# A change to a kernel

A Trainium2 kernel in Tile for eight cores. Each change is traced through the code before it is run; then its result is given, and at the end why.

## The inputs

From the reference program:

~~~python
kernel_name = 'mk_adaln_d1_jaxref_r4_ef538e'
~~~

The reference program's inputs, by name, type and shape, before any split over the cores:

~~~text
L0_attn_hidden_states: bfloat16 [4, 1024, 512]
L0_attn_Wq: bfloat16 [512, 512]
L0_attn_Wk: bfloat16 [512, 512]
L0_attn_Wv: bfloat16 [512, 512]
L0_attn_Wo: bfloat16 [512, 512]
L0_attn_bank_weights: bfloat16 [16, 4]
L0_attn_memories: bfloat16 [4, 16, 32, 32]
L0_attn_memory_norms: bfloat16 [4, 16, 32]
L0_ffn_w_gate: bfloat16 [512, 2048]
L0_ffn_w_up: bfloat16 [512, 2048]
L0_ffn_w_down: bfloat16 [2048, 512]
L0_c: bfloat16 [4, 512]
L0_wmod: bfloat16 [512, 3072]
~~~

## The kernel

This version passes the check below.

~~~python
from concourse import mybir, bass
from concourse.masks import make_identity
from concourse.libnrt import (
    TRN2_NUM_CORES_PER_NODE as NODE,
    PhysicalAddress,
    get_dma_mask_from_physical,
    logical_to_physical_core_id,
)
ET = mybir.EngineType
AF = mybir.ActivationFunctionType
OP = mybir.AluOpType
BF = mybir.dt.bfloat16
F32 = mybir.dt.float32
U16 = mybir.dt.uint16
AX = mybir.AxisListType.X
G = 256
TT = G // 128
NG = 512 // G
def input_shard_spec():
    return {
        "L0_attn_hidden_states": (("core_a", "core_b"), "hbm", None),
        "L0_c": (("core_a", "core_b"), None),
    }
def kernel(tc, ins, outs):
    nc = tc.nc
    V, S, T, P, D = nc.vector, nc.scalar, nc.tensor, nc.gpsimd, nc.sync
    x = ins["L0_attn_hidden_states"]
    out = outs[0][:, :, :].flatten().rearrange("(r p t f) -> r p t f", r=8, p=128, t=4)
    with (
        tc.sbuf_pool(name="const", bufs=1) as cp,
        tc.sbuf_pool(name="work", bufs=2) as wp,
        tc.psum_pool(name="ps", bufs=1) as pp,
    ):
        xs = cp.tile([128, 4, 512], BF, name="xs")
        xv = x[0].rearrange("(p t) f -> p t f", t=4)
        for g in range(NG):
            D.dma_start(out=xs[:, g * TT:(g + 1) * TT], in_=xv[:, g * TT:(g + 1) * TT])
        c4 = cp.tile([4, 128], BF, name="c4")
        D.dma_start(out=c4[:], in_=ins["L0_c"][0].rearrange("(k p) -> k p", p=128))
        mn = cp.tile([64, 32], BF, name="mn")
        P.dma_start(out=mn[:], in_=ins["L0_attn_memory_norms"][:, :, :].rearrange("n h d -> (n h) d"))
        bw = cp.tile([64, 4], BF, name="bw")
        for n in range(4):
            P.dma_start(out=bw[16 * n:16 * n + 16, :], in_=ins["L0_attn_bank_weights"][:, :])
        wq = cp.tile([128, 4, 512], BF, name="wq")
        D.dma_start(out=wq[:], in_=ins["L0_attn_Wq"][:, :].rearrange("(o p) i -> p o i", p=128))
        wmod = cp.tile([128, 4, 3072], BF, name="wmod")
        wmv = ins["L0_wmod"][:, :].rearrange("(k p) f -> p k f", p=128)
        D.dma_start(out=wmod[:, :, 0:1024], in_=wmv[:, :, 0:1024])
        mbd = cp.tile([128, 4, 4, 128], BF, name="mbd")
        P.memset(mbd[:], 0.0)
        memv = ins["L0_attn_memories"][:, :, :, :].rearrange("n (b h) d e -> h d b n e", h=4)
        for h in range(4):
            for b in range(4):
                D.dma_start(out=mbd[32 * h:32 * h + 32, b, :, 32 * h:32 * h + 32], in_=memv[h, :, b])
        wo = cp.tile([128, 4, 512], BF, name="wo")
        D.dma_start(out=wmod[:, :, 1024:1536], in_=wmv[:, :, 1024:1536])
        D.dma_start(out=wo[:], in_=ins["L0_attn_Wo"][:, :].rearrange("(o p) i -> p o i", p=128))
        D.dma_start(out=wmod[:, :, 1536:3072], in_=wmv[:, :, 1536:3072])
        wg = cp.tile([128, 4, 2048], BF, name="wg")
        wu = cp.tile([128, 4, 2048], BF, name="wu")
        wd = cp.tile([128, 4, 4, 512], BF, name="wd")
        for b in range(4):
            for w, nm in ((wg, "L0_ffn_w_gate"), (wu, "L0_ffn_w_up")):
                D.dma_start(out=w[:, :, 512 * b:512 * b + 512],
                            in_=ins[nm][:, :].rearrange("(k p) f -> p k f", p=128)[:, :, 512 * b:512 * b + 512])
        for b in range(4):
            D.dma_start(out=wd[:, b], in_=ins["L0_ffn_w_down"][512 * b:512 * b + 512, :].rearrange("(p j) f -> p j f", j=4))
        ident = cp.tile([128, 128], BF, name="ident")
        make_identity(nc, ident[:])
        sel = cp.tile([64, 16, 4, 32], BF, name="sel")
        V.tensor_copy(sel[:], ident[0:64, 0:64].rearrange("p (q h) -> p q h", h=4).unsqueeze(3).to_broadcast([64, 16, 4, 32]))
        ones = cp.tile([128, 128], BF, name="ones")
        V.memset(ones[:], 1.0)
        epsl = cp.tile([128, 1], F32, name="epsl")
        V.memset(epsl[:], 1e-5)
        cps = pp.tile([128, 4], BF, name="cps", tag="m", bufs=2)
        T.transpose(cps[:], c4[:], ident[0:4, 0:4])
        ce = cp.tile([128, 4], F32, name="ce")
        V.tensor_scalar(ce[:], cps[:], -80.0, None, OP.max)
        S.activation(ce[:], ce[:], AF.Exp, scale=-1.0)
        V.tensor_scalar(ce[:], ce[:], 1.0, None, OP.add)
        V.reciprocal(ce[:], ce[:])
        sc = cp.tile([128, 4], BF, name="sc")
        V.tensor_mul(sc[:], ce[:], cps[:])
        scb = cp.tile([128, 4, 128], BF, name="scb")
        for k in range(4):
            V.tensor_scalar(scb[:, k], ones[:], sc[:, k:k + 1], None, OP.mult)
        mod = cp.tile([128, 20], F32, name="mod")
        def modcols(lo, n):
            ps = pp.tile([128, n], F32, name="mps", tag="m", bufs=2)
            for m in range(n):
                for k in range(4):
                    T.matmul(ps[:, m:m + 1], wmod[:, k, (lo + m) * 128:(lo + m + 1) * 128], sc[:, k:k + 1], start=(k == 0), stop=(k == 3))
            V.tensor_copy(mod[:, lo:lo + n], ps[:])
        modcols(0, 8)
        V.tensor_scalar(mod[:, 4:8], mod[:, 4:8], 1.0, None, OP.add)
        wqT = cp.tile([128, 4, 512], BF, name="wqT")
        for i in range(4):
            ps = pp.tile([128, 4, 128], BF, name="tps", tag="m", bufs=2)
            for o in range(4):
                T.transpose(ps[:, o], wq[:, o, 128 * i:128 * i + 128], ident[:])
            V.tensor_copy(wqT[:, i], ps[:].rearrange("p a b -> p (a b)"))
        m16 = cp.tile([64, 4], F32, name="m16")
        V.tensor_reduce(m16[:], ident[0:64, 0:64].rearrange("p (n h) -> p n h", h=16), axis=AX, op=OP.add)
        m4 = cp.tile([64, 4], F32, name="m4")
        V.tensor_reduce(m4[:], ident[0:64, 0:64].rearrange("p (q h) -> p h q", h=4), axis=AX, op=OP.add)
        bmx = cp.tile([64, 1], F32, name="bmx")
        V.reduce_max(bmx[:], bw[:], axis=AX)
        bex = cp.tile([64, 4], F32, name="bex")
        V.tensor_scalar(bex[:], bw[:], bmx[:], None, OP.subtract)
        S.activation(bex[:], bex[:], AF.Exp)
        bsm = cp.tile([64, 1], F32, name="bsm")
        V.reduce_sum(bsm[:], bex[:], axis=AX)
        V.reciprocal(bsm[:], bsm[:])
        V.tensor_mul(bex[:], bex[:], m16[:])
        wact = cp.tile([64, 1], F32, name="wact")
        V.reduce_sum(wact[:], bex[:], axis=AX)
        V.tensor_mul(wact[:], wact[:], bsm[:])
        rs = cp.tile([64, 1], F32, name="rs")
        V.reduce_sum(rs[:], mn[:], axis=AX)
        g64 = cp.tile([64, 4, 16], F32, name="g64")
        V.tensor_copy(g64[:], m16[:].unsqueeze(2).to_broadcast([64, 4, 16]))
        aps = pp.tile([64, 1], F32, name="aps", tag="m", bufs=2)
        T.matmul(aps[:], g64[:].rearrange("p n h -> p (n h)"), rs[:], start=True, stop=True)
        act = cp.tile([64, 1], F32, name="act")
        V.tensor_scalar(act[:], aps[:], 1e-6, None, OP.is_ge)
        V.tensor_mul(wact[:], wact[:], act[:])
        mnr = cp.tile([64, 4, 32], BF, name="mnr")
        for h in range(4):
            V.tensor_scalar(mnr[:, h], mn[:], m4[:, h:h + 1], None, OP.mult)
        nps = pp.tile([128, 64], BF, name="nps", tag="m", bufs=2)
        T.transpose(nps[:], mnr[:].rearrange("p h d -> p (h d)"), ident[0:64, 0:64])
        nw = cp.tile([128, 4, 4, 4, 4], BF, name="nw")
        V.memset(nw[:], 0.0)
        for b in range(4):
            V.tensor_copy(nw[:, b, :, b, :], nps[:].rearrange("p (n b h) -> p n b h", n=4, b=4)[:, :, b, :])
        def norm_T(src, hT, add, mul):
            mv = wp.tile([128, TT, 2], F32, name="mv")
            for t in range(TT):
                st = wp.tile([128, 6], F32, name="st")
                V.bn_stats(st[:], src[t])
                V.bn_aggr(mv[:, t], st[:])
            rstd = wp.tile([128, TT], F32, name="rstd")
            S.activation(rstd[:], mv[:, :, 1], AF.Ln, bias=epsl[:])
            S.activation(rstd[:], rstd[:], AF.Exp, scale=-0.5)
            ps = pp.tile([128, 4, G], BF, name="hps", tag="m", bufs=2)
            for t in range(TT):
                xn = wp.tile([128, 512], BF, name="xn")
                V.tensor_scalar(xn[:], src[t], mv[:, t, 0:1], rstd[:, t:t + 1], OP.subtract, OP.mult)
                for k in range(4):
                    T.transpose(ps[:, k, 128 * t:128 * t + 128], xn[:, 128 * k:128 * k + 128], ident[:])
            for k in range(4):
                if k % 2:
                    S.activation(hT[:, k], ps[:, k], AF.Identity, bias=mod[:, add + k:add + k + 1], scale=mod[:, mul + k:mul + k + 1])
                else:
                    V.tensor_scalar(hT[:, k], ps[:, k], mod[:, mul + k:mul + k + 1], mod[:, add + k:add + k + 1], OP.mult, OP.add)
        x1 = cp.tile([128, 4, 512], BF, name="x1")
        woT = cp.tile([128, 4, 512], BF, name="woT")
        def prep_wo():
            modcols(8, 4)
            ga = mod[:, 8:12]
            s2 = cp.tile([128, 4], F32, name="s2")
            a2 = cp.tile([128, 4], F32, name="a2")
            V.tensor_scalar(s2[:], ga, 0.0, 0.5, OP.is_ge, OP.subtract)
            V.scalar_tensor_tensor(a2[:], ga, -1.0, ga, OP.mult, OP.max)
            V.scalar_tensor_tensor(ga, a2[:], 0.25, s2[:], OP.max, OP.mult)
            for o in range(4):
                V.tensor_scalar(wo[:, o], wo[:, o], mod[:, 8 + o:9 + o], 2.0, OP.mult, OP.mult)
            for i in range(4):
                ps = pp.tile([128, 4, 128], BF, name="tps", tag="m", bufs=2)
                for o in range(4):
                    T.transpose(ps[:, o], wo[:, o, 128 * i:128 * i + 128], ident[:])
                S.copy(woT[:, i], ps[:].rearrange("p a b -> p (a b)"))
        def attn_a(g):
            hT = wp.tile([128, 4, G], BF, name="hT")
            norm_T([xs[:, g * TT + t] for t in range(TT)], hT, 0, 4)
            sg = wp.tile([128, 4, G], BF, name="sg")
            for o2 in range(2):
                ps = pp.tile([128, 2, G], F32, name="qps", tag="a", bufs=4)
                for o in range(2):
                    for k in range(4):
                        T.matmul(ps[:, o], wqT[:, k, (2 * o2 + o) * 128:(2 * o2 + o + 1) * 128], hT[:, k], start=(k == 0), stop=(k == 3))
                r = wp.tile([128, 2, G], F32, name="r")
                S.activation(r[:], ps[:], AF.Relu, scale=-1.0)
                e = wp.tile([128, 2, G], BF, name="e")
                S.activation(e[:], r[:], AF.Exp, scale=-1.0)
                V.scalar_tensor_tensor(sg[:, 2 * o2:2 * o2 + 2], ps[:], 0.0, e[:], OP.max, OP.add)
            nm = pp.tile([64, G], F32, name="nm", tag="m", bufs=2)
            for b in range(4):
                T.matmul(nm[:], nw[:, b].rearrange("p n b h -> p (n b h)"), sg[:, b], start=(b == 0), stop=(b == 3))
            rc = wp.tile([64, G], F32, name="rc")
            V.tensor_scalar(rc[:], nm[:], 1e-6, None, OP.max)
            S.activation(rc[:], rc[:], AF.Ln)
            S.activation(rc[:], rc[:], AF.Exp, scale=-1.0)
            rb = wp.tile([64, G], BF, name="rb")
            V.tensor_scalar(rb[:], rc[:], wact[:], None, OP.mult)
            return sg, rb
        def attn_b(g, sg, rb):
            cmb = wp.tile([128, 4, G], BF, name="cmb")
            for b in range(4):
                cps_ = pp.tile([128, G], F32, name="cmps", tag="m", bufs=2)
                for n2 in range(2):
                    R = pp.tile([128, 2, G], F32, name="R", tag="a", bufs=4)
                    for n in range(2):
                        T.matmul(R[:, n], sel[:, (2 * n2 + n) * 4 + b].rearrange("p h d -> p (h d)"), rb[:], start=True, stop=True)
                    s = wp.tile([128, 2, G], BF, name="s")
                    V.tensor_tensor(s[:], R[:], sg[:, b].unsqueeze(1).to_broadcast([128, 2, G]), OP.mult)
                    for n in range(2):
                        T.matmul(cps_[:], mbd[:, b, 2 * n2 + n], s[:, n], start=(n2 == 0 and n == 0), stop=(n2 == 1 and n == 1))
                S.copy(cmb[:, b], cps_[:])
            for t in range(TT):
                ps = pp.tile([128, 512], F32, name="ops", tag="a", bufs=4)
                for b in range(4):
                    T.matmul(ps[:], cmb[:, b, 128 * t:128 * t + 128], woT[:, b], start=(b == 0), stop=(b == 3))
                V.tensor_tensor(x1[:, g * TT + t], ps[:], xs[:, g * TT + t], OP.add)
            h2 = wp.tile([128, 4, G], BF, name="h2")
            norm_T([x1[:, g * TT + t] for t in range(TT)], h2, 12, 16)
            return h2
        gbb = cp.tile([128, 512], F32, name="gbb")
        def prep_gb():
            gps = pp.tile([128, 512], F32, name="gps", tag="m", bufs=2)
            for k in range(4):
                T.matmul(gps[:], scb[:, k], wmod[:, k, 2560:3072], start=(k == 0), stop=(k == 3))
            s2 = wp.tile([128, 512], F32, name="sgb", tag="r")
            a2 = wp.tile([128, 512], F32, name="agb", tag="r")
            V.tensor_copy(gbb[:], gps[:])
            V.tensor_scalar(s2[:], gbb[:], 0.0, 0.5, OP.is_ge, OP.subtract)
            V.scalar_tensor_tensor(a2[:], gbb[:], -1.0, gbb[:], OP.mult, OP.max)
            V.scalar_tensor_tensor(gbb[:], a2[:], 0.25, s2[:], OP.max, OP.mult)
        def gate_up(b, h2):
            h = wp.tile([128, 4, G], BF, name="h", bufs=3)
            for j2 in range(2):
                gp = pp.tile([128, 2, G], F32, name="gp", tag="a", bufs=4)
                up = pp.tile([128, 2, G], F32, name="up", tag="a", bufs=4)
                for ps, w in ((gp, wg), (up, wu)):
                    for j in range(2):
                        for k in range(4):
                            wv = w[:, k, 512 * b:512 * b + 512].rearrange("p (m j) -> p j m", j=4)
                            T.matmul(ps[:, j], wv[:, 2 * j2 + j], h2[:, k], start=(k == 0), stop=(k == 3))
                sl = wp.tile([128, 2, G], BF, name="sl")
                S.activation(sl[:], gp[:], AF.Silu)
                uc = wp.tile([128, 2, G], BF, name="uc")
                S.copy(uc[:], up[:])
                V.tensor_tensor(h[:, 2 * j2:2 * j2 + 2], sl[:], uc[:], OP.mult)
            a = wp.tile([128, 4, G], BF, name="a")
            V.tensor_scalar(a[:].bitcast(U16), h[:].bitcast(U16), 0x7FFF, None, OP.bitwise_and)
            ev, od = a[:].rearrange("p (m j) g -> p j m g", j=2)[:, 0], a[:].rearrange("p (m j) g -> p j m g", j=2)[:, 1]
            c = wp.tile([128, 2, G], BF, name="c")
            n = wp.tile([128, 2, G], BF, name="n")
            V.tensor_tensor(c[:], ev, od, OP.is_ge)
            V.tensor_tensor(n[:], ev, od, OP.is_lt)
            f = wp.tile([128, 2, G], BF, name="f")
            V.tensor_tensor(f[:], a[:, 0:2], a[:, 2:4], OP.is_ge)
            q = wp.tile([128, 2, G], BF, name="q")
            V.tensor_tensor(q[:, 0], a[:, 0], a[:, 3], OP.is_ge)
            V.tensor_tensor(q[:, 1], a[:, 1], a[:, 2], OP.is_ge)
            k4 = wp.tile([128, 4, G], BF, name="k4")
            V.tensor_tensor(k4[:, 0:2], f[:], q[:], OP.add)
            V.tensor_tensor(k4[:, 2], f[:, 0], q[:, 1], OP.add)
            V.tensor_tensor(k4[:, 3], f[:, 1], q[:, 0], OP.add)
            V.tensor_tensor(k4[:, 0], k4[:, 0], c[:, 0], OP.add)
            V.tensor_tensor(k4[:, 1], k4[:, 1], n[:, 0], OP.add)
            V.tensor_tensor(k4[:, 2], k4[:, 2], n[:, 1], OP.add)
            V.tensor_tensor(k4[:, 3], k4[:, 3], c[:, 1], OP.add)
            hs = wp.tile([128, 4, G], BF, name="hs", bufs=3)
            V.scalar_tensor_tensor(hs[:, 0:2], k4[:, 0:2], 2.0, h[:, 0:2], OP.is_ge, OP.mult)
            V.scalar_tensor_tensor(hs[:, 2:4], k4[:, 2:4], 1.0, h[:, 2:4], OP.is_le, OP.mult)
            return hs
        outs_sb = cp.tile([128, 4, 512], BF, name="outs_sb")
        def down(b, hs, acc):
            for t in range(TT):
                for j in range(4):
                    T.matmul(acc[t][:], hs[:, j, 128 * t:128 * t + 128], wd[:, b, j], start=(b == 0 and j == 0), stop=(b == 3 and j == 3))
        def finish(g, acc):
            for t in range(TT):
                y = wp.tile([128, 512], BF, name="y")
                V.scalar_tensor_tensor(y[:], acc[t][:], 2.0, gbb[:], OP.mult, OP.mult)
                V.tensor_tensor(outs_sb[:, g * TT + t], y[:], x1[:, g * TT + t], OP.add)
        ab = [attn_a(g) for g in range(NG)]
        prep_wo()
        modcols(12, 8)
        V.tensor_scalar(mod[:, 16:20], mod[:, 16:20], 1.0, None, OP.add)
        prep_gb()
        h2s = [attn_b(g, *ab[g]) for g in range(NG)]
        for g in range(NG):
            acc = [pp.tile([128, 512], F32, name=f"acc{t}", tag="acc", bufs=2) for t in range(TT)]
            prev = None
            for b in range(4):
                hs = gate_up(b, h2s[g])
                if prev is not None:
                    down(b - 1, prev, acc)
                prev = hs
            down(3, prev, acc)
            finish(g, acc)
        every = cp.tile([128, 7, 4, 512], BF, name="every")
        with tc.collective(replica_groups=[list(range(8))], shared_outs=[every[:]], sems=4) as cc:
            for arm in tc.SwitchCoreId([ET.Pool, ET.SP], n=4 * NODE):
                rank = arm.logical % 8
                dst = logical_to_physical_core_id(arm.logical - rank, arm.node_id_4, trn_type="TRN2")
                if rank == 0:
                    cc.wait_entry_barrier(synchronizes=[every[:]])
                    for t in range(4):
                        D.dma_start(out=out[0, :, t], in_=outs_sb[:, t])
                        cc.wait_inc(cc.sems[t], 7 * 8, acquire=[every[:, :, t]])
                        D.dma_start(out=out[1:8, :, t].rearrange("r p f -> p r f"), in_=every[:, :, t])
                else:
                    mask = get_dma_mask_from_physical(arm.pa.phys, dst)
                    mask = sum(1 << e for e in [e for e in range(16) if mask >> e & 1][:8])
                    pa = PhysicalAddress.from_phys(dst)
                    for t in range(4):
                        cc.remote_dma(every[:, rank - 1, t], outs_sb[:, t], remote_sem=cc.sems[t],
                                      pid=pa.pnc, routing_id=pa.rid, dma_engine_mask=mask)
~~~

## The check

Each version is built for the chip and then run in the instruction-level simulator with its race detector on. The run must end, and the outputs must be finite and agree with the reference within bounds. A version can fail by a data race, a semaphore race, a deadlock, NaN or inf, wrong values, a read of memory that it has not written, or a refusal by the build. The simulator fills memory that was never written with NaN and refuses most reads of bytes that still belong to an earlier tile. Tile gives a tile its slot at its first write; tiles of one tag take their slots in the order in which the code first writes them, while other ready work may be reordered; a deadlock over slots is found when the kernel is built.

## Change 1, to the kernel above

~~~diff
--- before.py
+++ after.py
@@ -13,13 +13,11 @@
 F32 = mybir.dt.float32
 U16 = mybir.dt.uint16
 AX = mybir.AxisListType.X
-G = 256
-TT = G // 128
-NG = 512 // G
+ALL = ("core_a", "core_b", "hbm")
 def input_shard_spec():
     return {
         "L0_attn_hidden_states": (("core_a", "core_b"), "hbm", None),
-        "L0_c": (("core_a", "core_b"), None),
+        "L0_wmod": (None, ALL),
     }
 def kernel(tc, ins, outs):
     nc = tc.nc
@@ -31,268 +29,293 @@
         tc.sbuf_pool(name="work", bufs=2) as wp,
         tc.psum_pool(name="ps", bufs=1) as pp,
     ):
+        c16 = cp.tile([16, 128], BF, name="c16")
+        D.dma_start(out=c16[:], in_=ins["L0_c"][:, :].rearrange("b (k p) -> (b k) p", p=128))
+        wmod = cp.tile([128, 4, 384], BF, name="wmod")
+        D.dma_start(out=wmod[:], in_=ins["L0_wmod"][:, :].rearrange("(k p) f -> p k f", p=128))
         xs = cp.tile([128, 4, 512], BF, name="xs")
         xv = x[0].rearrange("(p t) f -> p t f", t=4)
-        for g in range(NG):
-            D.dma_start(out=xs[:, g * TT:(g + 1) * TT], in_=xv[:, g * TT:(g + 1) * TT])
-        c4 = cp.tile([4, 128], BF, name="c4")
-        D.dma_start(out=c4[:], in_=ins["L0_c"][0].rearrange("(k p) -> k p", p=128))
+        D.dma_start(out=xs[:, 0], in_=xv[:, 0])
+        bw = cp.tile([64, 4], BF, name="bw")
+        S.dma_start(out=bw[:].rearrange("(n h) k -> n h k", n=4), in_=ins["L0_attn_bank_weights"][:, :].unsqueeze(0).to_broadcast([4, 16, 4]))
         mn = cp.tile([64, 32], BF, name="mn")
-        P.dma_start(out=mn[:], in_=ins["L0_attn_memory_norms"][:, :, :].rearrange("n h d -> (n h) d"))
-        bw = cp.tile([64, 4], BF, name="bw")
-        for n in range(4):
-            P.dma_start(out=bw[16 * n:16 * n + 16, :], in_=ins["L0_attn_bank_weights"][:, :])
+        S.dma_start(out=mn[:], in_=ins["L0_attn_memory_norms"][:, :, :].rearrange("n h d -> (n h) d"))
         wq = cp.tile([128, 4, 512], BF, name="wq")
         D.dma_start(out=wq[:], in_=ins["L0_attn_Wq"][:, :].rearrange("(o p) i -> p o i", p=128))
-        wmod = cp.tile([128, 4, 3072], BF, name="wmod")
-        wmv = ins["L0_wmod"][:, :].rearrange("(k p) f -> p k f", p=128)
-        D.dma_start(out=wmod[:, :, 0:1024], in_=wmv[:, :, 0:1024])
-        mbd = cp.tile([128, 4, 4, 128], BF, name="mbd")
-        P.memset(mbd[:], 0.0)
-        memv = ins["L0_attn_memories"][:, :, :, :].rearrange("n (b h) d e -> h d b n e", h=4)
-        for h in range(4):
-            for b in range(4):
-                D.dma_start(out=mbd[32 * h:32 * h + 32, b, :, 32 * h:32 * h + 32], in_=memv[h, :, b])
+        D.dma_start(out=xs[:, 1:4], in_=xv[:, 1:4])
+        mem = cp.tile([128, 4, 4, 32], BF, name="mem")
+        D.dma_start(out=mem[:], in_=ins["L0_attn_memories"][:, :, :, :].rearrange("n (b h) d e -> (h d) n b e", b=4))
         wo = cp.tile([128, 4, 512], BF, name="wo")
-        D.dma_start(out=wmod[:, :, 1024:1536], in_=wmv[:, :, 1024:1536])
         D.dma_start(out=wo[:], in_=ins["L0_attn_Wo"][:, :].rearrange("(o p) i -> p o i", p=128))
-        D.dma_start(out=wmod[:, :, 1536:3072], in_=wmv[:, :, 1536:3072])
         wg = cp.tile([128, 4, 2048], BF, name="wg")
         wu = cp.tile([128, 4, 2048], BF, name="wu")
         wd = cp.tile([128, 4, 4, 512], BF, name="wd")
-        for b in range(4):
+        def load_gu(b):
             for w, nm in ((wg, "L0_ffn_w_gate"), (wu, "L0_ffn_w_up")):
                 D.dma_start(out=w[:, :, 512 * b:512 * b + 512],
                             in_=ins[nm][:, :].rearrange("(k p) f -> p k f", p=128)[:, :, 512 * b:512 * b + 512])
-        for b in range(4):
+        def load_d(b):
             D.dma_start(out=wd[:, b], in_=ins["L0_ffn_w_down"][512 * b:512 * b + 512, :].rearrange("(p j) f -> p j f", j=4))
+        load_gu(0)
+        load_gu(1)
+        load_d(0)
+        load_d(1)
+        load_gu(2)
+        load_gu(3)
+        load_d(2)
+        load_d(3)
         ident = cp.tile([128, 128], BF, name="ident")
         make_identity(nc, ident[:])
+        ones = cp.tile([128, 128], F32, name="ones")
+        V.memset(ones[:], 1.0)
+        mhalf = cp.tile([128, 1], F32, name="mhalf")
+        V.memset(mhalf[:], -0.5)
+        tt = cp.tile([128, 1], F32, name="tt")
+        S.activation(tt[:], ones[:, 0:1], AF.Exp)
+        cps = pp.tile([128, 16], BF, name="cps", tag="m", bufs=3)
+        T.transpose(cps[:], c16[:], ident[0:16, 0:16])
+        th = cp.tile([128, 16], F32, name="th")
+        S.activation(th[:], cps[:], AF.Tanh, scale=0.5)
+        sc = cp.tile([128, 4, 4], BF, name="sc")
+        V.scalar_tensor_tensor(sc[:].rearrange("p b k -> p (b k)"), th[:], 1.0, cps[:], OP.add, OP.mult)
+        mps = pp.tile([128, 3, 4], F32, name="mps", tag="m", bufs=3)
+        for i in range(3):
+            for k in range(4):
+                T.matmul(mps[:, i], wmod[:, k, 128 * i:128 * i + 128], sc[:, :, k], start=(k == 0), stop=(k == 3))
+        msrc = cp.tile([128, 8, 3], F32, name="msrc")
+        V.tensor_scalar(msrc[:].rearrange("p (b z) i -> p b z i", z=2),
+                        mps[:].rearrange("p i b -> p b i").unsqueeze(2).to_broadcast([128, 4, 2, 3]), 0.5, None, OP.mult)
+        mdst = cp.tile([128, 8, 3], F32, name="mdst")
+        with tc.collective(replica_groups=[list(range(8))], shared_outs=[mdst[:]], sems=1) as cc:
+            inc = cc.remote_dma_broadcast_einops(mdst[:], msrc[:], remote_sem=cc.sems[0], rearrange="R p S f -> S p R f")
+            cc.wait_inc(cc.sems[0], inc, acquire=[mdst[:]])
+        mod = cp.tile([128, 24], F32, name="mod")
+        V.tensor_copy(mod[:], mdst[:].rearrange("p r i -> p (r i)"))
+        m6 = mod[:].rearrange("p (a z k) -> p a z k", z=3, k=4)
+        V.tensor_scalar(m6[:, :, 1], mdst[:].rearrange("p r i -> p (r i)").rearrange("p (a z k) -> p a z k", z=3, k=4)[:, :, 1], 1.0, None, OP.add)
+        mnr = cp.tile([64, 4, 32], BF, name="mnr")
+        m4 = cp.tile([64, 4], BF, name="m4")
+        m16 = cp.tile([64, 4], F32, name="m16")
         sel = cp.tile([64, 16, 4, 32], BF, name="sel")
+        sel2 = cp.tile([64, 4, 32], BF, name="sel2")
+        m4f = cp.tile([64, 4], F32, name="m4f")
+        V.tensor_reduce(m16[:], ident[0:64, 0:64].rearrange("p (n h) -> p n h", h=16), axis=AX, op=OP.add)
+        V.tensor_reduce(m4f[:], ident[0:64, 0:64].rearrange("p (q h) -> p h q", h=4), axis=AX, op=OP.add)
+        V.tensor_copy(m4[:], m4f[:])
+        V.tensor_copy(sel2[:], m4[:].unsqueeze(2).to_broadcast([64, 4, 32]))
         V.tensor_copy(sel[:], ident[0:64, 0:64].rearrange("p (q h) -> p q h", h=4).unsqueeze(3).to_broadcast([64, 16, 4, 32]))
-        ones = cp.tile([128, 128], BF, name="ones")
-        V.memset(ones[:], 1.0)
-        epsl = cp.tile([128, 1], F32, name="epsl")
-        V.memset(epsl[:], 1e-5)
-        cps = pp.tile([128, 4], BF, name="cps", tag="m", bufs=2)
-        T.transpose(cps[:], c4[:], ident[0:4, 0:4])
-        ce = cp.tile([128, 4], F32, name="ce")
-        V.tensor_scalar(ce[:], cps[:], -80.0, None, OP.max)
-        S.activation(ce[:], ce[:], AF.Exp, scale=-1.0)
-        V.tensor_scalar(ce[:], ce[:], 1.0, None, OP.add)
-        V.reciprocal(ce[:], ce[:])
-        sc = cp.tile([128, 4], BF, name="sc")
-        V.tensor_mul(sc[:], ce[:], cps[:])
-        scb = cp.tile([128, 4, 128], BF, name="scb")
-        for k in range(4):
-            V.tensor_scalar(scb[:, k], ones[:], sc[:, k:k + 1], None, OP.mult)
-        mod = cp.tile([128, 20], F32, name="mod")
-        def modcols(lo, n):
-            ps = pp.tile([128, n], F32, name="mps", tag="m", bufs=2)
-            for m in range(n):
-                for k in range(4):
-                    T.matmul(ps[:, m:m + 1], wmod[:, k, (lo + m) * 128:(lo + m + 1) * 128], sc[:, k:k + 1], start=(k == 0), stop=(k == 3))
-            V.tensor_copy(mod[:, lo:lo + n], ps[:])
-        modcols(0, 8)
-        V.tensor_scalar(mod[:, 4:8], mod[:, 4:8], 1.0, None, OP.add)
+        def norm_T(src, a, act_k):
+            st = wp.tile([128, 6], F32, name="st")
+            V.bn_stats(st[:], src)
+            mv = wp.tile([128, 2], F32, name="mv")
+            V.bn_aggr(mv[:], st[:])
+            rstd = wp.tile([128, 1], F32, name="rstd")
+            V.tensor_scalar(rstd[:], mv[:, 1:2], 1e-5, None, OP.add)
+            P.tensor_tensor(rstd[:], rstd[:], mhalf[:], OP.pow)
+            xn = wp.tile([128, 512], BF, name="xn")
+            V.tensor_scalar(xn[:], src, mv[:, 0:1], rstd[:], OP.subtract, OP.mult)
+            ps = pp.tile([128, 4, 128], BF, name="hps", tag="m", bufs=3)
+            for k in range(4):
+                T.transpose(ps[:, k], xn[:, 128 * k:128 * k + 128], ident[:])
+            hT = wp.tile([128, 4, 128], BF, name="hT", bufs=3)
+            for k in range(4):
+                sh, scl = mod[:, 12 * a + k:12 * a + k + 1], mod[:, 12 * a + 4 + k:12 * a + 5 + k]
+                if k in act_k:
+                    S.activation(hT[:, k], ps[:, k], AF.Identity, bias=sh, scale=scl)
+                else:
+                    V.tensor_scalar(hT[:, k], ps[:, k], scl, sh, OP.mult, OP.add)
+            return hT
         wqT = cp.tile([128, 4, 512], BF, name="wqT")
-        for i in range(4):
-            ps = pp.tile([128, 4, 128], BF, name="tps", tag="m", bufs=2)
+        def prep_wq():
+            for i in range(4):
+                ps = pp.tile([128, 4, 128], BF, name="tps", tag="a", bufs=4)
+                for o in range(4):
+                    T.transpose(ps[:, o], wq[:, o, 128 * i:128 * i + 128], ident[:])
+                (S.copy if i % 2 else V.tensor_copy)(wqT[:, i], ps[:].rearrange("p a b -> p (a b)"))
+        nw = cp.tile([128, 4, 4, 4, 4], BF, name="nw")
+        mbd = cp.tile([128, 4, 4, 4, 32], BF, name="mbd")
+        def prep_norms():
+            P.memset(nw[:], 0.0)
+            for h in range(4):
+                V.tensor_scalar(mnr[:, h], mn[:], m4f[:, h:h + 1], None, OP.mult)
+            nps = pp.tile([128, 64], BF, name="nps", tag="m", bufs=3)
+            T.transpose(nps[:], mnr[:].rearrange("p h d -> p (h d)"), ident[0:64, 0:64])
+            for b in range(4):
+                V.tensor_copy(nw[:, b, :, b, :], nps[:].rearrange("p (n b h) -> p n b h", n=4, b=4)[:, :, b, :])
+        def prep_mem():
+            bmx = cp.tile([64, 1], F32, name="bmx")
+            V.reduce_max(bmx[:], bw[:], axis=AX)
+            bex = cp.tile([64, 4], F32, name="bex")
+            V.tensor_scalar(bex[:], bw[:], bmx[:], None, OP.subtract)
+            S.activation(bex[:], bex[:], AF.Exp)
+            bsm = cp.tile([64, 1], F32, name="bsm")
+            V.reduce_sum(bsm[:], bex[:], axis=AX)
+            V.reciprocal(bsm[:], bsm[:])
+            V.tensor_mul(bex[:], bex[:], m16[:])
+            wact = cp.tile([64, 1], F32, name="wact")
+            V.reduce_sum(wact[:], bex[:], axis=AX)
+            V.tensor_mul(wact[:], wact[:], bsm[:])
+            rs = cp.tile([64, 1], F32, name="rs")
+            V.reduce_sum(rs[:], mn[:], axis=AX)
+            g64 = cp.tile([64, 4, 16], F32, name="g64")
+            V.tensor_copy(g64[:], m16[:].unsqueeze(2).to_broadcast([64, 4, 16]))
+            aps = pp.tile([64, 1], F32, name="aps", tag="m", bufs=3)
+            T.matmul(aps[:], g64[:].rearrange("p n h -> p (n h)"), rs[:], start=True, stop=True)
+            act = cp.tile([64, 1], F32, name="act")
+            V.tensor_scalar(act[:], aps[:], 1e-6, None, OP.is_ge)
+            V.tensor_mul(wact[:], wact[:], act[:])
+            dg = cp.tile([64, 64], BF, name="dg")
+            V.tensor_scalar(dg[:], ident[0:64, 0:64], wact[:], None, OP.mult)
+            wps = pp.tile([128, 64], F32, name="wps", tag="m", bufs=3)
+            T.matmul(wps[:], sel2[:].rearrange("p h d -> p (h d)"), dg[:], start=True, stop=True)
+            wm = cp.tile([128, 4, 4, 4], BF, name="wm")
+            V.tensor_copy(wm[:].rearrange("p n b h -> p (n b h)"), wps[:])
+            for n in range(4):
+                V.tensor_tensor(mbd[:, n], mem[:, n].unsqueeze(2).to_broadcast([128, 4, 4, 32]),
+                                wm[:, n].unsqueeze(3).to_broadcast([128, 4, 4, 32]), OP.mult)
+        woT = cp.tile([128, 4, 512], BF, name="woT")
+        gbb = cp.tile([128, 512], F32, name="gbb")
+        def clip_gate(lo):
+            g = mod[:, lo:lo + 4]
+            s2 = cp.tile([128, 4], F32, name=f"s2{lo}")
+            a2 = cp.tile([128, 4], F32, name=f"a2{lo}")
+            V.tensor_scalar(s2[:], g, 0.0, 0.5, OP.is_ge, OP.subtract)
+            V.scalar_tensor_tensor(a2[:], g, -1.0, g, OP.mult, OP.max)
+            V.tensor_scalar(a2[:], a2[:], 0.25, 2.0, OP.max, OP.mult)
+            V.tensor_mul(g, a2[:], s2[:])
+        def prep_wo():
+            clip_gate(8)
             for o in range(4):
-                T.transpose(ps[:, o], wq[:, o, 128 * i:128 * i + 128], ident[:])
-            V.tensor_copy(wqT[:, i], ps[:].rearrange("p a b -> p (a b)"))
-        m16 = cp.tile([64, 4], F32, name="m16")
-        V.tensor_reduce(m16[:], ident[0:64, 0:64].rearrange("p (n h) -> p n h", h=16), axis=AX, op=OP.add)
-        m4 = cp.tile([64, 4], F32, name="m4")
-        V.tensor_reduce(m4[:], ident[0:64, 0:64].rearrange("p (q h) -> p h q", h=4), axis=AX, op=OP.add)
-        bmx = cp.tile([64, 1], F32, name="bmx")
-        V.reduce_max(bmx[:], bw[:], axis=AX)
-        bex = cp.tile([64, 4], F32, name="bex")
-        V.tensor_scalar(bex[:], bw[:], bmx[:], None, OP.subtract)
-        S.activation(bex[:], bex[:], AF.Exp)
-        bsm = cp.tile([64, 1], F32, name="bsm")
-        V.reduce_sum(bsm[:], bex[:], axis=AX)
-        V.reciprocal(bsm[:], bsm[:])
-        V.tensor_mul(bex[:], bex[:], m16[:])
-        wact = cp.tile([64, 1], F32, name="wact")
-        V.reduce_sum(wact[:], bex[:], axis=AX)
-        V.tensor_mul(wact[:], wact[:], bsm[:])
-        rs = cp.tile([64, 1], F32, name="rs")
-        V.reduce_sum(rs[:], mn[:], axis=AX)
-        g64 = cp.tile([64, 4, 16], F32, name="g64")
-        V.tensor_copy(g64[:], m16[:].unsqueeze(2).to_broadcast([64, 4, 16]))
-        aps = pp.tile([64, 1], F32, name="aps", tag="m", bufs=2)
-        T.matmul(aps[:], g64[:].rearrange("p n h -> p (n h)"), rs[:], start=True, stop=True)
-        act = cp.tile([64, 1], F32, name="act")
-        V.tensor_scalar(act[:], aps[:], 1e-6, None, OP.is_ge)
-        V.tensor_mul(wact[:], wact[:], act[:])
-        mnr = cp.tile([64, 4, 32], BF, name="mnr")
-        for h in range(4):
-            V.tensor_scalar(mnr[:, h], mn[:], m4[:, h:h + 1], None, OP.mult)
-        nps = pp.tile([128, 64], BF, name="nps", tag="m", bufs=2)
-        T.transpose(nps[:], mnr[:].rearrange("p h d -> p (h d)"), ident[0:64, 0:64])
-        nw = cp.tile([128, 4, 4, 4, 4], BF, name="nw")
-        V.memset(nw[:], 0.0)
-        for b in range(4):
-            V.tensor_copy(nw[:, b, :, b, :], nps[:].rearrange("p (n b h) -> p n b h", n=4, b=4)[:, :, b, :])
-        def norm_T(src, hT, add, mul):
-            mv = wp.tile([128, TT, 2], F32, name="mv")
-            for t in range(TT):
-                st = wp.tile([128, 6], F32, name="st")
-                V.bn_stats(st[:], src[t])
-                V.bn_aggr(mv[:, t], st[:])
-            rstd = wp.tile([128, TT], F32, name="rstd")
-            S.activation(rstd[:], mv[:, :, 1], AF.Ln, bias=epsl[:])
-            S.activation(rstd[:], rstd[:], AF.Exp, scale=-0.5)
-            ps = pp.tile([128, 4, G], BF, name="hps", tag="m", bufs=2)
-            for t in range(TT):
-                xn = wp.tile([128, 512], BF, name="xn")
-                V.tensor_scalar(xn[:], src[t], mv[:, t, 0:1], rstd[:, t:t + 1], OP.subtract, OP.mult)
-                for k in range(4):
-                    T.transpose(ps[:, k, 128 * t:128 * t + 128], xn[:, 128 * k:128 * k + 128], ident[:])
-            for k in range(4):
-                if k % 2:
-                    S.activation(hT[:, k], ps[:, k], AF.Identity, bias=mod[:, add + k:add + k + 1], scale=mod[:, mul + k:mul + k + 1])
-                else:
-                    V.tensor_scalar(hT[:, k], ps[:, k], mod[:, mul + k:mul + k + 1], mod[:, add + k:add + k + 1], OP.mult, OP.add)
-        x1 = cp.tile([128, 4, 512], BF, name="x1")
-        woT = cp.tile([128, 4, 512], BF, name="woT")
-        def prep_wo():
-            modcols(8, 4)
-            ga = mod[:, 8:12]
-            s2 = cp.tile([128, 4], F32, name="s2")
-            a2 = cp.tile([128, 4], F32, name="a2")
-            V.tensor_scalar(s2[:], ga, 0.0, 0.5, OP.is_ge, OP.subtract)
-            V.scalar_tensor_tensor(a2[:], ga, -1.0, ga, OP.mult, OP.max)
-            V.scalar_tensor_tensor(ga, a2[:], 0.25, s2[:], OP.max, OP.mult)
-            for o in range(4):
-                V.tensor_scalar(wo[:, o], wo[:, o], mod[:, 8 + o:9 + o], 2.0, OP.mult, OP.mult)
+                V.tensor_scalar(wo[:, o], wo[:, o], mod[:, 8 + o:9 + o], None, OP.mult)
             for i in range(4):
-                ps = pp.tile([128, 4, 128], BF, name="tps", tag="m", bufs=2)
+                ps = pp.tile([128, 4, 128], BF, name="tps", tag="a", bufs=4)
                 for o in range(4):
                     T.transpose(ps[:, o], wo[:, o, 128 * i:128 * i + 128], ident[:])
-                S.copy(woT[:, i], ps[:].rearrange("p a b -> p (a b)"))
+                (S.copy if i % 2 else V.tensor_copy)(woT[:, i], ps[:].rearrange("p a b -> p (a b)"))
+        def prep_gb():
+            clip_gate(20)
+            gps = pp.tile([128, 512], F32, name="gps", tag="a", bufs=4)
+            for k in range(4):
+                dgb = wp.tile([128, 128], F32, name="dgb")
+                P.tensor_scalar(dgb[:], ident[:], mod[:, 20 + k:21 + k], None, OP.mult)
+                T.matmul(gps[:, 128 * k:128 * k + 128], ones[:], dgb[:], start=True, stop=True)
+            S.copy(gbb[:], gps[:])
+        x1 = cp.tile([128, 4, 512], BF, name="x1")
+        sgs = cp.tile([128, 4, 4, 128], BF, name="sgs")
         def attn_a(g):
-            hT = wp.tile([128, 4, G], BF, name="hT")
-            norm_T([xs[:, g * TT + t] for t in range(TT)], hT, 0, 4)
-            sg = wp.tile([128, 4, G], BF, name="sg")
-            for o2 in range(2):
-                ps = pp.tile([128, 2, G], F32, name="qps", tag="a", bufs=4)
-                for o in range(2):
-                    for k in range(4):
-                        T.matmul(ps[:, o], wqT[:, k, (2 * o2 + o) * 128:(2 * o2 + o + 1) * 128], hT[:, k], start=(k == 0), stop=(k == 3))
-                r = wp.tile([128, 2, G], F32, name="r")
-                S.activation(r[:], ps[:], AF.Relu, scale=-1.0)
-                e = wp.tile([128, 2, G], BF, name="e")
-                S.activation(e[:], r[:], AF.Exp, scale=-1.0)
-                V.scalar_tensor_tensor(sg[:, 2 * o2:2 * o2 + 2], ps[:], 0.0, e[:], OP.max, OP.add)
-            nm = pp.tile([64, G], F32, name="nm", tag="m", bufs=2)
+            hT = norm_T(xs[:, g], 0, (1, 3))
+            ps = pp.tile([128, 4, 128], F32, name="qps", tag="a", bufs=4)
+            for o in range(4):
+                for k in range(4):
+                    T.matmul(ps[:, o], wqT[:, k, 128 * o:128 * o + 128], hT[:, k], start=(k == 0), stop=(k == 3))
+            r = wp.tile([128, 4, 128], F32, name="r")
+            S.activation(r[:], ps[:], AF.Relu, scale=-1.0)
+            e = wp.tile([128, 4, 128], BF, name="e")
+            S.activation(e[:], r[:], AF.Exp, scale=-1.0)
+            V.scalar_tensor_tensor(sgs[:, g], ps[:], 0.0, e[:], OP.max, OP.add)
+        def attn_b(g):
+            sg = sgs[:, g]
+            nm = pp.tile([64, 128], F32, name="nm", tag="m", bufs=3)
             for b in range(4):
                 T.matmul(nm[:], nw[:, b].rearrange("p n b h -> p (n b h)"), sg[:, b], start=(b == 0), stop=(b == 3))
-            rc = wp.tile([64, G], F32, name="rc")
+            rc = wp.tile([64, 128], F32, name="rc")
             V.tensor_scalar(rc[:], nm[:], 1e-6, None, OP.max)
-            S.activation(rc[:], rc[:], AF.Ln)
-            S.activation(rc[:], rc[:], AF.Exp, scale=-1.0)
-            rb = wp.tile([64, G], BF, name="rb")
-            V.tensor_scalar(rb[:], rc[:], wact[:], None, OP.mult)
-            return sg, rb
-        def attn_b(g, sg, rb):
-            cmb = wp.tile([128, 4, G], BF, name="cmb")
+            rb = wp.tile([64, 128], BF, name="rb")
+            with nc.allow_low_precision("bf16 operand of the next matmul"):
+                V.reciprocal(rb[:], rc[:])
+            cps_ = pp.tile([128, 4, 128], F32, name="cmps", tag="m", bufs=3)
             for b in range(4):
-                cps_ = pp.tile([128, G], F32, name="cmps", tag="m", bufs=2)
-                for n2 in range(2):
-                    R = pp.tile([128, 2, G], F32, name="R", tag="a", bufs=4)
-                    for n in range(2):
-                        T.matmul(R[:, n], sel[:, (2 * n2 + n) * 4 + b].rearrange("p h d -> p (h d)"), rb[:], start=True, stop=True)
-                    s = wp.tile([128, 2, G], BF, name="s")
-                    V.tensor_tensor(s[:], R[:], sg[:, b].unsqueeze(1).to_broadcast([128, 2, G]), OP.mult)
-                    for n in range(2):
-                        T.matmul(cps_[:], mbd[:, b, 2 * n2 + n], s[:, n], start=(n2 == 0 and n == 0), stop=(n2 == 1 and n == 1))
-                S.copy(cmb[:, b], cps_[:])
-            for t in range(TT):
-                ps = pp.tile([128, 512], F32, name="ops", tag="a", bufs=4)
-                for b in range(4):
-                    T.matmul(ps[:], cmb[:, b, 128 * t:128 * t + 128], woT[:, b], start=(b == 0), stop=(b == 3))
-                V.tensor_tensor(x1[:, g * TT + t], ps[:], xs[:, g * TT + t], OP.add)
-            h2 = wp.tile([128, 4, G], BF, name="h2")
-            norm_T([x1[:, g * TT + t] for t in range(TT)], h2, 12, 16)
-            return h2
-        gbb = cp.tile([128, 512], F32, name="gbb")
-        def prep_gb():
-            gps = pp.tile([128, 512], F32, name="gps", tag="m", bufs=2)
-            for k in range(4):
-                T.matmul(gps[:], scb[:, k], wmod[:, k, 2560:3072], start=(k == 0), stop=(k == 3))
-            s2 = wp.tile([128, 512], F32, name="sgb", tag="r")
-            a2 = wp.tile([128, 512], F32, name="agb", tag="r")
-            V.tensor_copy(gbb[:], gps[:])
-            V.tensor_scalar(s2[:], gbb[:], 0.0, 0.5, OP.is_ge, OP.subtract)
-            V.scalar_tensor_tensor(a2[:], gbb[:], -1.0, gbb[:], OP.mult, OP.max)
-            V.scalar_tensor_tensor(gbb[:], a2[:], 0.25, s2[:], OP.max, OP.mult)
-        def gate_up(b, h2):
-            h = wp.tile([128, 4, G], BF, name="h", bufs=3)
-            for j2 in range(2):
-                gp = pp.tile([128, 2, G], F32, name="gp", tag="a", bufs=4)
-                up = pp.tile([128, 2, G], F32, name="up", tag="a", bufs=4)
-                for ps, w in ((gp, wg), (up, wu)):
-                    for j in range(2):
+                R = pp.tile([128, 4, 128], F32, name="R", tag="a", bufs=4)
+                for n in range(4):
+                    T.matmul(R[:, n], sel[:, n * 4 + b].rearrange("p h d -> p (h d)"), rb[:], start=True, stop=True)
+                s = wp.tile([128, 4, 128], BF, name="s")
+                sgb = sg[:, b].unsqueeze(1).to_broadcast([128, 4, 128])
+                if b % 2:
+                    Rb = wp.tile([128, 4, 128], BF, name="Rb")
+                    S.copy(Rb[:], R[:])
+                    V.tensor_tensor(s[:], Rb[:], sgb, OP.mult)
+                else:
+                    V.tensor_tensor(s[:], R[:], sgb, OP.mult)
+                for n in range(4):
+                    T.matmul(cps_[:, b], mbd[:, n, b].rearrange("p h e -> p (h e)"), s[:, n], start=(n == 0), stop=(n == 3))
+            cmb = wp.tile([128, 4, 128], BF, name="cmb")
+            S.copy(cmb[:], cps_[:])
+            ps = pp.tile([128, 512], F32, name="ops", tag="m", bufs=3)
+            for b in range(4):
+                T.matmul(ps[:], cmb[:, b], woT[:, b], start=(b == 0), stop=(b == 3))
+            V.tensor_tensor(x1[:, g], ps[:], xs[:, g], OP.add)
+            return norm_T(x1[:, g], 1, (0, 1, 2, 3) if g else (1, 3))
+        def gate_up(u, h2):
+            sl = wp.tile([128, 4, 2, 128], BF, name="sl")
+            uc = wp.tile([128, 4, 2, 128], BF, name="uc")
+            for z in range(2):
+                b = 2 * u + z
+                for w, dst, fn in ((wg, sl, AF.Silu), (wu, uc, AF.Copy)):
+                    ps = pp.tile([128, 4, 128], F32, name="gu", tag="a", bufs=4)
+                    wv = w[:, :, 512 * b:512 * b + 512].rearrange("p k (m j) -> p k j m", j=4)
+                    for j in range(4):
                         for k in range(4):
-                            wv = w[:, k, 512 * b:512 * b + 512].rearrange("p (m j) -> p j m", j=4)
-                            T.matmul(ps[:, j], wv[:, 2 * j2 + j], h2[:, k], start=(k == 0), stop=(k == 3))
-                sl = wp.tile([128, 2, G], BF, name="sl")
-                S.activation(sl[:], gp[:], AF.Silu)
-                uc = wp.tile([128, 2, G], BF, name="uc")
-                S.copy(uc[:], up[:])
-                V.tensor_tensor(h[:, 2 * j2:2 * j2 + 2], sl[:], uc[:], OP.mult)
-            a = wp.tile([128, 4, G], BF, name="a")
+                            T.matmul(ps[:, j], wv[:, k, j], h2[:, k], start=(k == 0), stop=(k == 3))
+                    S.activation(dst[:, :, z], ps[:], fn)
+            h = wp.tile([128, 4, 256], BF, name="h")
+            V.tensor_tensor(h[:], sl[:].rearrange("p j z g -> p j (z g)"), uc[:].rearrange("p j z g -> p j (z g)"), OP.mult)
+            a = wp.tile([128, 4, 256], BF, name="a")
             V.tensor_scalar(a[:].bitcast(U16), h[:].bitcast(U16), 0x7FFF, None, OP.bitwise_and)
-            ev, od = a[:].rearrange("p (m j) g -> p j m g", j=2)[:, 0], a[:].rearrange("p (m j) g -> p j m g", j=2)[:, 1]
-            c = wp.tile([128, 2, G], BF, name="c")
-            n = wp.tile([128, 2, G], BF, name="n")
-            V.tensor_tensor(c[:], ev, od, OP.is_ge)
+            ev, od = a[:, 0:4:2], a[:, 1:4:2]
+            M = wp.tile([128, 4, 256], BF, name="M")
+            V.tensor_tensor(M[:, 0:4:3], ev, od, OP.max)
+            V.tensor_tensor(M[:, 1:3], ev, od, OP.min)
+            n = wp.tile([128, 2, 256], BF, name="n")
             V.tensor_tensor(n[:], ev, od, OP.is_lt)
-            f = wp.tile([128, 2, G], BF, name="f")
-            V.tensor_tensor(f[:], a[:, 0:2], a[:, 2:4], OP.is_ge)
-            q = wp.tile([128, 2, G], BF, name="q")
-            V.tensor_tensor(q[:, 0], a[:, 0], a[:, 3], OP.is_ge)
-            V.tensor_tensor(q[:, 1], a[:, 1], a[:, 2], OP.is_ge)
-            k4 = wp.tile([128, 4, G], BF, name="k4")
-            V.tensor_tensor(k4[:, 0:2], f[:], q[:], OP.add)
-            V.tensor_tensor(k4[:, 2], f[:, 0], q[:, 1], OP.add)
-            V.tensor_tensor(k4[:, 3], f[:, 1], q[:, 0], OP.add)
-            V.tensor_tensor(k4[:, 0], k4[:, 0], c[:, 0], OP.add)
-            V.tensor_tensor(k4[:, 1], k4[:, 1], n[:, 0], OP.add)
-            V.tensor_tensor(k4[:, 2], k4[:, 2], n[:, 1], OP.add)
-            V.tensor_tensor(k4[:, 3], k4[:, 3], c[:, 1], OP.add)
-            hs = wp.tile([128, 4, G], BF, name="hs", bufs=3)
-            V.scalar_tensor_tensor(hs[:, 0:2], k4[:, 0:2], 2.0, h[:, 0:2], OP.is_ge, OP.mult)
-            V.scalar_tensor_tensor(hs[:, 2:4], k4[:, 2:4], 1.0, h[:, 2:4], OP.is_le, OP.mult)
+            w = wp.tile([128, 2, 256], BF, name="w")
+            V.tensor_tensor(w[:], M[:, 0:2], M[:, 2:4], OP.is_ge)
+            st = wp.tile([128, 2, 256], BF, name="sct")
+            V.tensor_tensor(st[:, 0], w[:, 0], w[:, 1], OP.add)
+            V.tensor_scalar(st[:, 1], st[:, 0], -1.0, 2.0, OP.mult, OP.add)
+            kp = wp.tile([128, 4, 256], BF, name="kp")
+            V.tensor_tensor(kp[:, 0:4:2], st[:], n[:], OP.is_gt)
+            V.tensor_tensor(kp[:, 1:4:2], st[:], kp[:, 0:4:2], OP.subtract)
+            hs = wp.tile([128, 4, 2, 128], BF, name="hs", bufs=3)
+            V.tensor_tensor(hs[:].rearrange("p j z g -> p j (z g)"), h[:], kp[:], OP.mult)
             return hs
         outs_sb = cp.tile([128, 4, 512], BF, name="outs_sb")
-        def down(b, hs, acc):
-            for t in range(TT):
+        def down(u, hs, acc):
+            for z in range(2):
                 for j in range(4):
-                    T.matmul(acc[t][:], hs[:, j, 128 * t:128 * t + 128], wd[:, b, j], start=(b == 0 and j == 0), stop=(b == 3 and j == 3))
+                    T.matmul(acc[:], hs[:, j, z], wd[:, 2 * u + z, j], start=(u == 0 and z == 0 and j == 0), stop=(u == 1 and z == 1 and j == 3))
         def finish(g, acc):
-            for t in range(TT):
-                y = wp.tile([128, 512], BF, name="y")
-                V.scalar_tensor_tensor(y[:], acc[t][:], 2.0, gbb[:], OP.mult, OP.mult)
-                V.tensor_tensor(outs_sb[:, g * TT + t], y[:], x1[:, g * TT + t], OP.add)
-        ab = [attn_a(g) for g in range(NG)]
+            y = wp.tile([128, 512], BF, name="y")
+            V.tensor_tensor(y[:], acc[:], gbb[:], OP.mult)
+            V.tensor_tensor(outs_sb[:, g], y[:], x1[:, g], OP.add)
+        prep_wq()
+        attn_a(0)
+        prep_norms()
+        prep_mem()
         prep_wo()
-        modcols(12, 8)
-        V.tensor_scalar(mod[:, 16:20], mod[:, 16:20], 1.0, None, OP.add)
+        h2 = {}
+        h2[0] = attn_b(0)
+        for g in range(1, 4):
+            attn_a(g)
+        tt2 = cp.tile([128, 1], F32, name="tt2")
+        S.activation(tt2[:], sgs[:, 3, 0, 0:1], AF.Silu)
         prep_gb()
-        h2s = [attn_b(g, *ab[g]) for g in range(NG)]
-        for g in range(NG):
-            acc = [pp.tile([128, 512], F32, name=f"acc{t}", tag="acc", bufs=2) for t in range(TT)]
-            prev = None
-            for b in range(4):
-                hs = gate_up(b, h2s[g])
-                if prev is not None:
-                    down(b - 1, prev, acc)
-                prev = hs
-            down(3, prev, acc)
-            finish(g, acc)
+        pend = []
+        def flush(n):
+            while len(pend) > n:
+                g, u, hs, acc = pend.pop(0)
+                down(u, hs, acc)
+                if u == 1:
+                    finish(g, acc)
+        h2[1] = attn_b(1)
+        for g in range(4):
+            if g + 2 < 4:
+                h2[g + 2] = attn_b(g + 2)
+            acc = pp.tile([128, 512], F32, name="acc", tag="acc", bufs=1)
+            for u in range(2):
+                hs = gate_up(u, h2[g])
+                pend.append((g, u, hs, acc))
+                flush(1)
+        flush(0)
         every = cp.tile([128, 7, 4, 512], BF, name="every")
         with tc.collective(replica_groups=[list(range(8))], shared_outs=[every[:]], sems=4) as cc:
             for arm in tc.SwitchCoreId([ET.Pool, ET.SP], n=4 * NODE):
~~~

### Trace

1. The diff, in order.
 - Header: `G`, `TT`, `NG` go. `L0_c` leaves the shard spec, and `L0_wmod` is split 8 ways by columns.
 - Loads: `c16` [16,128], `wmod` [128,4,384], `mem` [128,4,4,32]; `bw` by one DMA on `S`; the weight order changes.
 - Modulation: `sc`, `mps` (tag m), `msrc`, a new collective into `mdst`, then `mod` [128,24].
 - Masks and norms: `sel2`, `m4f`; `norm_T` uses `P...OP.pow`, one 128-token tile at a time.
 - Memory: `mbd` built from `wm`, with the bank weight folded in.
 - Gates: `clip_gate`; `gbb` from `ones` and `dgb`.
 - Attention and FFN: `sgs`, one-bank tiles, a new 2-of-4 selection, the `pend` queue.
 - PSUM: m 3, a 4, acc 1.

2. Column split. 3072/8 = 384 columns per rank, so rank r holds blocks 3r..3r+2. `msrc` slot 2b+z holds batch b. Batch-major, half-minor ranks match `out` with `r=8`, so slot r carries batch r//2. `"R p S f -> S p R f"` sends source R, slot S to rank S, slot R. Then `"p r i -> p (r i)"` gives block 3r+i: 24 blocks, with shift 0..3, scale 4..7, gate 8..11, second half from 12. `m6[:, :, 1]` covers 4..7 and 16..19, as the old code added 1.

3. Scaling of c. `sc` is (tanh(c/2)+1)·c = 2·silu(c), and the 0.5 in `msrc` restores it. Row (b k) of `c16` becomes column 4b+k, and `sc[:, :, k]` is [128,4]. The three groups of `mps` run one after another, so a later `start` clears only bits and the finished sums remain.

4. First collective. Is `mdst` read too early? `cc.wait_inc(cc.sems[0], inc, acquire=[mdst[:]])` precedes both readers. No line touches `mdst` earlier, and its tag has one tile. How the broadcast learns that its peers are ready is not printed, so nothing is concluded from that.

5. The `bw` load: `S.dma_start(out=bw[:].rearrange("(n h) k -> n h k", n=4), in_=...to_broadcast([4, 16, 4]))`. The SBUF side has dim 0 = n, 4 entries of 16 partitions; dim 1 = h, 16 entries of one partition; dim 2 = k, 4 elements. So a non-leading dim steps whole partitions. Can the two dims fold into one of 64? The source has step 0 over n and step 4 over h, so they do not fold on both sides.

6. Consequence. The Trainium skill on DMA states that such an SBUF pattern builds, but the partition comes from dim 0 only and later steps run inside that partition's row. Then n selects partitions 0, 16, 32, 48. In each, 16 runs of 8 bytes fill 128 bytes from the start of `bw`, whose own row is 8 bytes. Trip h=0 lands correctly; h=1 lands 8 bytes on in partition 0, not in partition 1; h=15 starts 120 bytes on.
 Partitions 1..15, 17..31, 33..47 and 49..63 of `bw` get nothing. The removed code used four DMAs to `bw[16 * n:16 * n + 16, :]`, with partitions only in dim 0.

7. First reader: `V.reduce_max(bmx[:], bw[:], axis=AX)` reads all 64 partitions. No other line writes `bw`. Under that addressing 60 rows are unwritten. If the simulator instead steps partitions flatly, the load is right; the printed lines do not show which it does.

8. `mem`: `"n (b h) d e -> (h d) n b e"` has h step 1024 and d step 32, which merge into 128 rows. The SBUF side keeps partitions in dim 0, so this load is sound.

9. `mbd`. `wps[(h d), q]` = wact[q] where q%4 == h, else 0, so `mbd` is block diagonal with the weight inside. `rb` is then only the reciprocal of at least 1e-6, written to bf16 under `nc.allow_low_precision`.

10. `norm_T`. Both `P.tensor_tensor(... OP.pow)` inputs are SBUF, which GpSimd may reach; its PSUM bar is not met. `P.tensor_scalar(dgb...)` also uses SBUF. The gate product is 2·max(|g|,0.25)·(±0.5), so the dropped factors of 2 in `wo` and `finish` agree. `ones` and `dgb` are both F32, and their product gives g[j] in every row.

11. Selection. `M` = (max01, min01, min23, max23). `w` = (max01≥min23, min01≥max23), whose sum is how many of the first pair stay; the other pair keeps 2 minus that. `st > n` keeps the even one for st 2, or st 1 with ev≥od. The odd one gets the remainder. Ties go to the lower index, as before.

12. Slots. PSUM is 3+4+1 = 8 banks. `acc` has one slot: at g=1, u=0 `flush(1)` runs `down(1)` and `finish(0)` before g=1's first write to `acc`. `hT` has 3: the order is A0, H0, A1, A2, A3, H1, H2, H3. Slots come from a free pool, so A2 and A3 take those of finished A tiles while H0 stays. H0, H1, H2 fill all three at g=0; H3 comes after the last read of H0 in `gate_up`. `hs` has 3 and `pend` holds at most 2. No cycle appears.

13. Final exchange: `outs_sb` is fully written by `finish` for g=0..3, and the send and wait lines are unchanged.

14. Weighing. The arithmetic and slots close. The open fault is step 5: the stated DMA addressing leaves 60 of 64 `bw` rows unwritten, and `reduce_max` reads them. It would hold on every schedule, with stray writes beside `bw` secondary. The forecast is a read of unwritten memory, with real doubt because a simulator that steps partitions flatly would let this pass.

Verdict before the run: it reads memory that it has not written, or goes out of bounds (chance of passing: 42 in 100).

### Result

The version read memory that it had not written, or went out of bounds.

~~~text
concourse.bass_interp.WorkerFailure: Worker process crashed during simulation: 1 (exit code 1), 2 (exit code 1), 3 (exit code 1), 4 (exit code 1), 5 (exit code 1), 6 (exit code 1), 8 (exit code 1)
Worker 1 raised ValueError: bw_109: access pattern [[64, 4], [1, 64]] at element offset 0, with 2-byte elements, spans bytes [0, 128) of each partition, counted from the tensor's first byte there, but the tensor's bytes there are [0, 8). On trn2 a run past the end does not wrap into the next partition: it lands on whatever is allocated after the tensor in the same one. Keep the access inside the tensor, or allocate one tensor that covers the whole range
(The other workers' errors are in this exception's `raised`, and on stderr.)
~~~

## Trying a fix

Steps 5 to 7 found this fault. The refused pattern on `bw_109`, [[64, 4], [1, 64]] in 2-byte elements, is the `bw` load of step 5: four starts 16 partitions apart, then 64 elements, bytes [0, 128), in a row that holds [0, 8).

~~~diff
--- before.py
+++ after.py
@@ -38,5 +38,6 @@
         D.dma_start(out=xs[:, 0], in_=xv[:, 0])
         bw = cp.tile([64, 4], BF, name="bw")
-        S.dma_start(out=bw[:].rearrange("(n h) k -> n h k", n=4), in_=ins["L0_attn_bank_weights"][:, :].unsqueeze(0).to_broadcast([4, 16, 4]))
+        for n in range(4):
+            S.dma_start(out=bw[16 * n:16 * n + 16, :], in_=ins["L0_attn_bank_weights"][:, :])
         mn = cp.tile([64, 32], BF, name="mn")
         S.dma_start(out=mn[:], in_=ins["L0_attn_memory_norms"][:, :, :].rearrange("n h d -> (n h) d"))
~~~

Each of the four loads takes its 16 partitions from dim 0 and writes 4 elements, 8 bytes, in each row, so all 64 rows of `bw` are written inside the tensor before `reduce_max`. The loads stay on `S`, and only three more DMAs are issued. The remaining risk is a second fault that the refused load hid: the first collective, the slots of tag `m`, or the bf16 rounding of the weight folded into `mbd`. Chance of passing: 77 in 100.

The patched version passed the check.

The run confirms that, with the four loads, the kernel meets the whole check; it was not run on a chip. The patch cures the fault: all 64 rows of `bw` are written inside the tile. It gives up only the merge of the `bw` load into one DMA, and keeps the queue `S`. The second faults that the forecast feared did not show, and the printed code shows no other place to mend.

## Why change 1 failed

The deciding rule is from the Trainium skill on DMA: the partition comes from dim 0 alone, and a run past the row's end stays in the same partition. Before the change each load of `bw` named one range of 16 partitions in dim 0 and 4 elements in a row, so no later dim stepped partitions.

On a chip the load would go wrong too: the skill page reports measured trn2 DMAs writing unrelated bytes. There 60 of the 64 rows would stay unwritten while `reduce_max` reads them, and bytes 8 to 127, counted from the tile's first byte, would be overwritten in four partitions (not run).

The trace in hindsight. The forecast was right. Steps 5 and 6 decided it, and the 60 unwritten rows recount correctly. Step 14's "a read of unwritten memory" is a later consequence; the message stops at the out-of-bounds write that step 6 had already described. The doubt in steps 7 and 14 about a simulator that steps partitions flatly is settled: it does not, and refuses the access. Step 10's "both `P.tensor_tensor(... OP.pow)` inputs are SBUF" holds. Step 12's slot argument holds: the patched version keeps those lines, builds without a deadlock over slots and passes. Step 4 left the broadcast's readiness unconcluded, since its code is not printed; the patched version passes with that collective unchanged.

To carry over. When several DMAs into partition ranges are merged into one, check that the SBUF side steps partitions in its leading dim only, and compare each later run's bytes with the tile's row.
